# A change to a kernel

A Trainium2 kernel in raw Bass. Each change is traced through the code before it is run; then its result is given, and at the end why.

## The inputs

The reference program's inputs, by name, type and shape:

~~~text
x: float32 [256, 1024]
src: int32 [8192]
dst: int32 [8192]
L0_gnn_W_hh: float32 [2048, 1024]
L0_gnn_b_hh: float32 [1024]
L0_gnn_W_oo: float32 [2048, 1024]
L0_gnn_b_oo: float32 [1024]
L0_gnn_W_ho: float32 [2048, 1024]
L0_gnn_b_ho: float32 [1024]
L0_gnn_W_a: float32 [1024, 1]
L0_gnn_b_a: float32 [1]
L0_gnn_W_hn: float32 [2048, 1024]
L0_gnn_b_hn: float32 [1024]
L0_gnn_W_on: float32 [2048, 1024]
L0_gnn_b_on: float32 [1024]
L0_ffn_hasher_w: float32 [32, 1024]
L0_ffn_keys: float32 [256, 32]
L0_ffn_values_down: float32 [256, 1024, 32]
L0_ffn_values_up: float32 [256, 32, 1024]
L0_ffn_scale: float32 [1]
~~~

## The kernel

This version passes the check below. Parts that the changes do not touch are left out, as marked.

~~~python
from contextlib import ExitStack
import concourse.bass as bass
from concourse import mybir
from concourse.alu_op_type import AluOpType as ALU
F32 = mybir.dt.float32
F32R = mybir.dt.float32r
BF16 = mybir.dt.bfloat16
F16 = mybir.dt.float16
I32 = mybir.dt.int32
U32 = mybir.dt.uint32
ACT = mybir.ActivationFunctionType
RMAX = bass.bass_isa.ReduceOp.max
P = 128
N = 256
NT = N // P
D = 1024
C = D // P
HALF = 512
NH = 64
PADN = N + 2 * NH
PADZ = N + NH
E = 8192
ET = E // P
FIRST_TILE = [0, 1, 6, ET]
BATCH = 2 * P
# ... lines 26 to 31 stand in the diff
GX = 16
# ... lines 33 to 39 stand in the diff
NEVER = -3.0e38
BLOCKS = GX * PD // P
def gnn_ffn(nc, x, src, dst, W_hh, b_hh, W_oo, b_oo, W_ho, b_ho, W_a, b_a, W_hn, b_hn, W_on, b_on,
            hasher_w, keys, values_down, values_up, scale, out):
    ctx = ExitStack()
    with ctx:
        def sb(name, shape, dt=F32, where=ctx):
            return where.enter_context(nc.sbuf_tensor(name, shape, dt))
        def sem(name):
            return ctx.enter_context(nc.semaphore(name))
        raw = sb("raw", [P, 2, UNIT])
# ... lines 51 to 56 stand in the diff
        iota = sb("iota", [P, N])
# ... lines 58 to 66 stand in the diff
        peak = sb("peak", [P, ET])
        ex = sb("ex", [P, ET])
# ... lines 69 to 109 stand in the diff
        topi = sb("topi", [P, NT, 8], U32)
        topf = sb("topf", [P, NT, 8])
        tope = sb("tope", [P, NT, 8])
        tsum = sb("tsum", [P, NT, 2])
        route = sb("route", [P, NT, XP])
        rtmp = sb("rtmp", [P, 2, XP])
        act_g = sb("act_g", [P, NT, GX * PD])
        gw = sb("gw", [P, NT, GX * PD])
        gT_hi = sb("gT_hi", [P, BLOCKS, N], F32R)
        gT_lo = sb("gT_lo", [P, BLOCKS, N], F32R)
        ps = ctx.enter_context(nc.psum_tensor("ps", [P, 8 * HALF], F32))
        def bank(b, n=1):
            return ps[:, b * HALF:(b + n) * HALF]
        turned_cn = [[bank(4 * k + 2 * t, 2).rearrange("p (c n) -> p c n", c=C) for t in range(NT)]
                     for k in range(2)]
        high_cn = bank(4, 4).rearrange("p (c n) -> p c n", c=C)
        x_loaded = [sem(f"x_loaded{t}") for t in range(NT)]
        idx_loaded = sem("idx_loaded")
        small_loaded = sem("small_loaded")
        edge_loaded = sem("edge_loaded")
        batch_loaded = [sem(f"batch_loaded{s}") for s in range(2)]
        loaded = [sem(f"loaded{s}") for s in range(2)]
        hi_ready = [sem(f"hi_ready{s}") for s in range(2)]
        lo_ready = [sem(f"lo_ready{s}") for s in range(2)]
        used = [sem(f"used{s}") for s in range(2)]
        consts = sem("consts")
        pool_chain = sem("pool_chain")
        chain = sem("chain")
        var_ready = sem("var_ready")
        root_ready = sem("root_ready")
        norm_ready = sem("norm_ready")
# ... lines 141 to 144 left out
        feat_done = sem("feat_done")
        feathi_ready = sem("feathi_ready")
# ... lines 147 to 149 left out
        smallT = sem("smallT")
        small_ready = sem("small_ready")
# ... lines 152 to 155 left out
        gathered = sem("gathered")
        pen_ready = sem("pen_ready")
        dot_done = sem("dot_done")
        seg_done = sem("seg_done")
        segall_ready = sem("segall_ready")
        peak_done = sem("peak_done")
# ... lines 162 to 168 stand in the diff
        pTn_ready = sem("pTn_ready")
# ... lines 170 to 175 stand in the diff
        sim_done = sem("sim_done")
        top_ready = sem("top_ready")
        tope_ready = sem("tope_ready")
# ... lines 179 to 188 left out
        def rows(w, half, quarter):
# ... lines 190 to 197 left out
        def half(t, s, j, down=False):
            if down:
                return t[:, s, :].rearrange("p (n k) -> p n k", n=GX)[:, :, j * 4 * PD:(j + 1) * 4 * PD]
            return t[:, s, j * UNIT // 2:(j + 1) * UNIT // 2]
        def tokens(t3, c, t):
            return t3[:, c, NH:NH + P] if t == 0 else t3[:, c, 4 * NH:PADN]
        def token_columns(k, t):
            if t == 1:
                return ((4 * NH, 0, P),)
            return ((NH, NH, NH), (2 * NH, 0, NH)) if k == 0 else ((2 * NH, 0, P),)
        block = ctx.enter_context(nc.Block())
        @block.sync
        def _(sp):
            x_v = x.rearrange("(t p) n -> p t n", p=P)
            for t in range(NT):
                sp.dma_start(xt[:, t, :], x_v[:, t, :]).then_inc(x_loaded[t], 16)
            for u in range(WUNITS):
# ... lines 215 to 220 stand in the diff
            sp.dma_start(raw_down, down_v[:, 0:GX, :]).then_inc(loaded[0], 16)
            with sp.Fori(0, NG - 1) as g:
                sp.wait_ge(lo_ready[0], 2 * g + 2 * (SLOT_W + 1))
                sp.dma_start(raw_down, down_v[:, bass.ds((g + 1) * GX, GX), :]).then_inc(loaded[0], 16)
                sp.wait_ge(lo_ready[1], 2 * g + 2 * SLOT_W)
                sp.dma_start(raw_up[1], up_v[:, bass.ds(g * BLOCKS, BLOCKS), :]).then_inc(loaded[1], 16)
            sp.wait_ge(lo_ready[0], 2 * LAST)
            sp.dma_start(raw_up[0], up_v[:, (NG - 1) * BLOCKS:NG * BLOCKS, :]).then_inc(loaded[0], 16)
            out_v = out.rearrange("(t p) n -> p t n", p=P)
            for t in range(NT):
                sp.wait_ge(out_ready, t + 1)
                sp.dma_start(out_v[:, t, :], xt[:, t, :]).then_inc(stored, 16)
            sp.wait_ge(stored, 16 * NT)
        @block.gpsimd
        def _(pool):
            def load_batch(b, s):
                pool.dma_start(idx_b[:, s, 0, :], src[bass.ds(b * BATCH, BATCH)].partition_broadcast(P))\
                    .then_inc(batch_loaded[s], 16)
                pool.dma_start(idx_b[:, s, 1, :], dst[bass.ds(b * BATCH, BATCH)].partition_broadcast(P))\
# ... lines 240 to 242 left out
            made = [0]
            def constant(ins):
                made[0] += 1
# ... lines 246 to 256 stand in the diff
                    constant(nc.gpsimd.memset(T[:, :, at:at + NH].bitcast(F32), 0.0))
            for col, part, base in ((0, 0, NH), (0, NH, 0), (1, 0, P), (1, NH, P + NH)):
                constant(nc.gpsimd.iota(node[part:part + NH, col:col + 1], pattern=[[0, 1]], base=base,
                                        channel_multiplier=1, allow_small_or_imprecise_dtypes=True))
            constant(nc.gpsimd.iota(row_no[:], pattern=[[0, 1]], base=0, channel_multiplier=1,
# ... lines 262 to 268 stand in the diff
                    pool.wait_ge(onehot_ready, 2 * i - 1 + s)
# ... lines 270 to 299 stand in the diff
                    for to, at, w in token_columns(k, t):
                        last = nc.scalar.activation(nT_hi[:, :, to:to + w], turned_cn[k][t][:, :, at:at + w], ACT.Copy)
                    last.then_inc(turned_hi, 1)
            def hi(s, n, first=False, down=False, other=False):
                act.wait_ge(loaded[s], 16 * n + 16)
                for j in range(2):
                    if not first:
                        act.wait_ge(used[s], 2 * n + (0 if other else j - 1))
# ... lines 308 to 314 stand in the diff
                                     bank(4 + 2 * h, 2), ACT.Copy).then_inc(feathi_ready, 1)
            hi(1, 0, first=True)
            turn_hi(0)
# ... lines 318 to 320 left out
            def table_hi(k, h):
                for t in range(NT):
                    if t == 0:
                        act.wait_ge(table_done, 2 * (k - 1) + h + 1)
                    else:
                        act.wait_ge(used[1], 4 * k + 2 * h + 2)
                    act.wait_ge(gathered, FIRST_TILE[k])
                    nc.scalar.activation(tab_hi[:, 2 * h + t, :], bank(4 * h + 2 * t, 2), ACT.Copy)\
# ... lines 329 to 333 left out
                hi(1, 2 * k + 1)
                hi(0, 2 * k + 2)
                table_hi(k, 1)
# ... lines 337 to 342 stand in the diff
            nc.scalar.activation(ex_16[:], ex[:], ACT.Copy).then_inc(ex_ready, 1)
            hi(0, 8)
            hi(1, 8)
            act.wait_ge(paired, ET)
            nc.scalar.activation(pT[:], bank(4, 2).rearrange("p (t n) -> p t n", t=NT)[:, :, 0:N], ACT.Copy)\
                .then_inc(pT_ready, 1)
            act.wait_ge(z_ready, 1)
            nc.scalar.activation(zT_hi[:, :, 0:NH], high_cn[:, :, 0:NH], ACT.Copy)
            nc.scalar.activation(zT_hi[:, :, 2 * NH:PADZ], high_cn[:, :, NH:N], ACT.Copy).then_inc(zhi_ready, 1)
            hi(0, 9)
            hi(1, 9)
            hi(0, SLOT_W, down=True, other=True)
            root(1)
# ... lines 356 to 362 left out
            def silu(g):
                act.wait_ge(used[0], 2 * g + 2 * (SLOT_W + 1))
# ... lines 365 to 380 left out
            hi(0, LAST, other=True)
            gT_hi_part(NG - 1)
        @block.vector
        def _(dve):
            links = [0]
            def link(ins):
                links[0] += 1
                ins.then_inc(chain, 1)
                dve.wait_ge(chain, links[0])
            def lo(s, n, down=False):
                for j in range(2):
                    dve.wait_ge(hi_ready[s], 2 * n + (j + 1))
# ... lines 393 to 418 stand in the diff
                    for to, at, w in token_columns(k, t):
# ... lines 420 to 427 stand in the diff
                    last = nc.vector.tensor_scalar(onehot[:, 1, 2 * a + j, 0:P], idx_b[:, 0, a, 0:P], number, None,
                                                   ALU.is_equal)
            last.then_inc(picker_ready, 1)
            dve.wait_ge(group_loaded, 16)
            nc.vector.tensor_reduce(group_ends[:, 0:1], group_rows, mybir.AxisListType.X, ALU.min)
            link(nc.vector.tensor_reduce(group_ends[:, 1:2], group_rows, mybir.AxisListType.X, ALU.max))
            nc.vector.tensor_scalar(group_ends[:, 2:3], group_ends[:, 0:1], float(P), None, ALU.is_lt)
            link(nc.vector.tensor_scalar(group_ends[:, 3:4], group_ends[:, 1:2], float(P), 2.0, ALU.is_ge, ALU.mult))
            nc.vector.tensor_tensor(group_ends[:, 4:5], group_ends[:, 2:3], group_ends[:, 3:4], ALU.add)
# ... lines 437 to 442 stand in the diff
                nc.vector.tensor_tensor(feat_lo[:, both, :].rearrange("p c e -> p (c e)"), bank(4 + 2 * h, 2),
                                        feat_hi[:, both, :].rearrange("p c e -> p (c e)").bitcast(F32),
                                        ALU.subtract).then_inc(featlo_ready, 1)
# ... lines 446 to 455 stand in the diff
            def table_lo(k, h):
                for t in range(NT):
                    dve.wait_ge(tabhi_ready, 4 * (k - 1) + 2 * h + t + 1)
                    nc.vector.tensor_tensor(tab_lo[:, 2 * h + t, :], bank(4 * h + 2 * t, 2),
                                            tab_hi[:, 2 * h + t, :].bitcast(F32), ALU.subtract)\
                        .then_inc(tablo_ready, 1)
            def make_onehot(b, s, free=True):
                dve.wait_ge(batch_loaded[s], 32 * (b // 2 + 1))
                if free:
                    dve.wait_ge(gathered, 2 * b - 2)
                for a in range(2):
                    for j in range(2):
                        last = nc.vector.tensor_scalar(onehot[:, s, 2 * a + j, :], idx_b[:, s, a, :],
                                                       node[:, j:j + 1], None, ALU.is_equal)
                last.then_inc(onehot_ready, 1)
            def edge_tile(i, q):
                dve.wait_ge(gathered, i + 1)
                nc.vector.scalar_tensor_tensor(out=junk[:], in0=bank(2 * q, 2), scalar=0.0, in1=wa_b[:],
                                               op0=ALU.max, op1=ALU.mult,
                                               accum_out=logit[:, bass.ds(i, 1)]).then_inc(dot_done, 1)
                if not isinstance(i, int) or i:
                    dve.wait_ge(seg_done, i)
                nc.vector.tensor_scalar(pen[:], iota[:], idx_col[:, 1, bass.ds(i, 1)], NEVER,
                                        ALU.not_equal, ALU.mult).then_inc(pen_ready, 1)
                dve.wait_ge(pen_ready, i + 1)
                dve.wait_ge(dot_done, i + 1)
                nc.vector.scalar_tensor_tensor(out=segmax[:], in0=pen[:], scalar=logit[:, bass.ds(i, 1)],
                                               in1=segmax[:], op0=ALU.add, op1=ALU.max).then_inc(seg_done, 1)
# ... lines 484 to 486 left out
            dve.wait_ge(small_ready, 1)
            dve.wait_ge(edge_loaded, 32)
# ... lines 489 to 501 left out
            def loop_onehot(it, s):
                dve.wait_ge(batch_loaded[s], 32 * it + 128)
                dve.wait_ge(gathered, 4 * it + 2 * s + 10)
# ... lines 505 to 518 left out
            def edge_peak(i, s):
                nc.vector.scalar_tensor_tensor(out=junk2[:, s, :], in0=iota[:], scalar=idx_col[:, 1, bass.ds(i, 1)],
                                               in1=segall[:], op0=ALU.is_equal, op1=ALU.mult,
                                               accum_out=peak[:, bass.ds(i, 1)]).then_inc(peak_done, 1)
            for s in range(2):
                edge_peak(s, s)
            with dve.Fori(1, ET // 2) as i:
# ... lines 526 to 528 left out
            dve.wait_ge(peak_done, ET)
            link(nc.vector.tensor_scalar(peak[:], peak[:], ba_b[:, 0:1], None, ALU.add))
            link(nc.vector.tensor_scalar(logit[:], logit[:], ba_b[:, 0:1], None, ALU.add))
            nc.vector.tensor_tensor(peak[:], logit[:], peak[:], ALU.subtract).then_inc(diff_ready, 1)
# ... lines 533 to 577 stand in the diff
            dve.wait_ge(sim_done, 1)
            link(nc.vector.tensor_copy(sim[:], bank(2).rearrange("p (t n) -> p t n", t=NT)))
            for t in range(NT):
                last = nc.vector.max(top[:, t, :], sim[:, t, :])
            link(last)
            for t in range(NT):
                nc.vector.tensor_scalar(tope[:, t, TOPK:2 * TOPK], top[:, t, 0:TOPK], top[:, t, 0:1], None,
                                        ALU.subtract)
# ... lines 586 to 588 left out
            link(nc.vector.tensor_copy(topf[:], topi[:]))
            dve.wait_ge(tope_ready, NT)
            link(nc.vector.reciprocal(tsum[:, :, 1], tsum[:, :, 0]))
            for t in range(NT):
# ... lines 593 to 595 left out
                for k in range(1, TOPK):
                    link(nc.vector.tensor_scalar(rtmp[:, t, :], iota[:], topf[:, t, k:k + 1], tope[:, t, k:k + 1],
                                                 ALU.is_equal, ALU.mult))
                    link(nc.vector.tensor_tensor(route[:, t, :], route[:, t, :], rtmp[:, t, :], ALU.add))
            def weigh(g):
                dve.wait_ge(silu_ready, g + 1)
                for t in range(NT):
                    w = route[:, t, bass.ds(g * GX, GX)].unsqueeze(2).to_broadcast([P, GX, PD])
                    last = nc.vector.tensor_tensor(gw[:, t, :].rearrange("p (n w) -> p n w", n=GX),
                                                   act_g[:, t, :].rearrange("p (n w) -> p n w", n=GX), w, ALU.mult)
                last.then_inc(gw_ready, 1)
            def gT_lo_part(g):
                dve.wait_ge(gThi_ready, g + 1)
                nc.vector.tensor_tensor(gT_lo[:].rearrange("p b n -> p (b n)"), bank(6, 2),
# ... lines 610 to 615 stand in the diff
                gT_lo_part(g - 1)
                weigh(g)
                lo(0, g + (SLOT_W + 1), down=True)
                lo(1, g + SLOT_W)
            gT_lo_part(NG - 2)
            weigh(NG - 1)
            lo(0, LAST)
            gT_lo_part(NG - 1)
            for t in range(NT):
                dve.wait_ge(summed, t + 1)
                nc.vector.scalar_tensor_tensor(out=xt[:, t, :], in0=bank(2 * t, 2), scalar=scale_b[:, 0:1],
                                               in1=xt[:, t, :], op0=ALU.mult, op1=ALU.add).then_inc(out_ready, 1)
        @block.tensor
        def _(pe):
            def transpose(o, i):
                k = i.shape[0]
                return nc.tensor.transpose(o, i, ident[0:k, 0:k])
            def turn(k):
                for t in range(NT):
                    pe.wait_ge(norm_ready, k * NT + t + 1)
                    for c in range(C):
# ... lines 637 to 643 stand in the diff
                for c in range(C):
                    for t in range(NT):
                        last = nc.tensor.matmul(bank(4 + 2 * h, 2)[:, c * P:(c + 1) * P],
                                                nf[:, t, :].rearrange("p (q c) -> p c q", c=C)[:, c, :],
                                                onehot[:, 1, 2 * h + t, 0:P].bitcast(F32),
                                                start=t == 0, stop=t == NT - 1)
# ... lines 650 to 670 stand in the diff
                for c in quarters:
                    if first is not None:
                        pe.wait_ge(tablo_ready, 4 * (first - 1) + c + 1)
                    for h in range(2):
                        for part, tab in enumerate((tab_hi, tab_lo)):
                            last = nc.tensor.matmul(bank(2 * q + h), onehot[:, s, c, odd * P:(odd + 1) * P],
                                                    tab[:, c, h * HALF:(h + 1) * HALF],
                                                    start=c == 0 and part == 0,
                                                    stop=c == quarters[-1] and part == 1)
                last.then_inc(gathered, 1)
            def project(k, h):
# ... lines 682 to 689 stand in the diff
                            pe.wait_ge(lo_ready[s], 2 * (2 * k + h) + cc // 2 + 1)
                        c = 4 * s + cc
                        for t in range(NT):
                            for g in range(2):
                                last = three(bank(4 * h + 2 * t + g), tokens(nT_hi, c, t), tokens(nT_lo, c, t),
                                             w_hi[s][:, cc, g * HALF:(g + 1) * HALF],
                                             w_lo[s][:, cc, g * HALF:(g + 1) * HALF],
                                             start=h == 0 and c == 0, stop=c == C - 1)
                            if c == C - 1 and t == 0:
# ... lines 699 to 704 stand in the diff
                    for cc in range(4):
                        if cc % 2 == 0:
                            pe.wait_ge(lo_ready[s], 2 * h + cc // 2 + 1)
                        c = 4 * s + cc
                        for g in range(2):
                            last = three(bank(6 + g), feat_hi[:, C * h + c, :], feat_lo[:, C * h + c, :],
                                         w_hi[s][:, cc, g * HALF:(g + 1) * HALF],
                                         w_lo[s][:, cc, g * HALF:(g + 1) * HALF],
                                         start=h == 0 and c == 0, stop=False)
# ... lines 714 to 721 stand in the diff
            for k in (1, 2):
                if k == 2:
# ... lines 724 to 728 left out
                for i in range(FIRST_TILE[k], min(FIRST_TILE[k + 1], 2 * GROUP)):
# ... lines 730 to 732 left out
                    gather(pair_of(i), (i // 2) % 2, i % 2, first=k if i == FIRST_TILE[k] else None)
# ... lines 734 to 738 left out
            with pe.Fori(0, EG - 2) as it:
                which = pe.value_load(halves[0:1, bass.ds(it + 2, 1)], min_val=1, max_val=3)
# ... lines 741 to 744 left out
                with pe.If(which == 3):
                    gather_group(it, (0, 1, 2, 3))
# ... lines 747 to 770 stand in the diff
            new_nodes(nT_hi, nT_lo, own, 13, True)
            new_nodes(nT_hi, nT_lo, own, 14, False)
# ... lines 773 to 795 stand in the diff
                    last = nc.tensor.matmul(high_cn[:, c, :], nf[:, t, :].rearrange("p (q c) -> p c q", c=C)[:, c, :],
# ... lines 797 to 803 stand in the diff
            new_nodes(zT_hi, zT_lo, messages, 19, False, stop=True)
            turn(1)
            pe.wait_ge(turned_lo, 2 * NT)
            for c in range(C):
                for part, aT in enumerate((nT_hi, nT_lo)):
                    last = nc.tensor.matmul(bank(1)[0:PD, 0:N], hashT[:, c, :], aT[:, c, 2 * NH:PADN].bitcast(F32),
                                            start=c == 0 and part == 0, stop=c == C - 1 and part == 1)
            last.then_inc(hT_done, 1)
            pe.wait_ge(hT_copied, 1)
            for t in range(NT):
                last = nc.tensor.matmul(bank(2)[:, t * N:(t + 1) * N], hT_sb[:, t * P:(t + 1) * P], keysT[:],
# ... lines 815 to 818 left out
            def down(g):
                for c in range(C):
                    if c % 4 == 0:
                        pe.wait_ge(lo_ready[0], 2 * g + (2 * SLOT_W + c // 4 + 1))
                    for t in range(NT):
                        cols = slice((2 + 2 * t) * NH, (4 + 2 * t) * NH)
                        last = three(bank(4 + t), nT_hi[:, c, cols], nT_lo[:, c, cols],
                                     down_hi[:, c, :, :], down_lo[:, c, :, :], start=c == 0, stop=c == C - 1)
                    if c % 4 == 3:
                        last.then_inc(used[0], 1)
# ... lines 829 to 841 left out
            def up(g):
                pe.wait_ge(gTlo_ready, g + 1)
                for b in range(BLOCKS):
                    if b % 2 == 0:
                        pe.wait_ge(lo_ready[1], 2 * g + (2 * SLOT_W + b // 2 + 1))
                    for t in range(NT):
                        last = up_block(1, b, t)
                    if b % 2 == 1:
                        last.then_inc(used[1], 1)
# ... lines 851 to 860 left out
            pe.wait_ge(lo_ready[0], 2 * LAST + 2)
# ... lines 862 to 883 left out
~~~

## The check

Each version is built for the chip and then run in the instruction-level simulator with its race detector on. The run must end, and the outputs must be finite and agree with the reference within bounds. A version can fail by a data race, a semaphore race, a deadlock, NaN or inf, wrong values, a read of memory that it has not written, or a refusal by the build. The simulator fills memory that was never written with NaN and refuses most reads of bytes that still belong to an earlier tile. The race detector takes semaphore waits and drains, with what follows from them, as order. Queue order serves between TensorE's matmuls and transposes, except in the row-tile case below; on another engine it does not order a compute instruction's write after an earlier compute instruction's read, whatever the distance. It also counts as data races, when nothing orders them, two engines on one PSUM bank and 32-partition quadrant, reads included; two matmuls from different row tiles of one tiling mode into one bank and quadrant; and two Pool instructions in which different Q7 cores both read or both write the same 16 partitions, the cores being counted from each operand's start partition. A wait on an engine's compute instruction covers its earlier compute instructions. Most reads of SBUF or PSUM bytes last written under another tensor's name are refused, padding included.

## Change 1, to the kernel above

~~~diff
--- before.py
+++ after.py
@@ -26,6 +26,9 @@
 NB = E // BATCH
 GROUP = 4
 EG = ET // GROUP
+OB = 4
+HEAD_START = 4
+POOL_TILES = 40
 XP = 256
 PD = 32
 TOPK = 4
@@ -33,7 +36,7 @@
 NG = XP // GX
 UNIT = 4096
 WUNITS = 20
-POOL_UNITS = [(0, 7), (1, 7), (0, 8)]
+POOL_UNITS = [(0, 7), (1, 7)]
 SLOT_W = WUNITS // 2
 LAST = SLOT_W + NG
 EPS = 1e-5
@@ -51,6 +54,7 @@
         whi = sb("whi", [P, 2, UNIT], F32R)
         wlo = sb("wlo", [P, 2, UNIT], F32R)
         xt = sb("xt", [P, NT, D])
+        wa_b = xt[:, 1, :]
         nf = sb("nf", [P, NT, D])
         nT_hi = sb("nT_hi", [P, C, PADN], F32R)
         nT_lo = sb("nT_lo", [P, C, PADN], F32R)
@@ -58,9 +62,10 @@
         node = sb("node", [P, 2])
         row_no = sb("row_no", [P, 1])
         ident = sb("ident", [P, P])
-        ones = sb("ones", [P, P])
-        sel = sb("sel", [5, 5, P])
-        bias = sb("bias", [5, D])
+        sel = sb("sel", [5, 5, P], F32R)
+        sel_ones = sb("sel_ones", [5, 1])
+        bias_hi = sb("bias_hi", [5, D], F32R)
+        bias_lo = sb("bias_lo", [5, D], F32R)
         segmax = sb("segmax", [P, N])
         segall = sb("segall", [P, N])
         logit = sb("logit", [P, ET])
@@ -69,41 +74,45 @@
         ex_16 = sb("ex_16", [P, ET], F16)
         ex_hi = sb("ex_hi", [P, ET])
         ex_lo = sb("ex_lo", [P, ET])
+        src_neg = sb("src_neg", [P, ET])
         idx_col = sb("idx_col", [P, 2, ET])
-        hashT = sb("hashT", [P, C, PD])
-        keysT = sb("keysT", [PD, XP])
         scale_b = sb("scale_b", [P, 1])
         ba_b = sb("ba_b", [P, 1])
         stats = sb("stats", [P, NT, 2, 6])
         mv = sb("mv", [P, NT, 2])
-        ln = sb("ln", [P, 6, NT])
+        ln = sb("ln", [P, 5, NT])
         with ExitStack() as early:
             idx_rows = sb("idx_rows", [ET, 2, P], I32, early)
             idx_rowf = sb("idx_rowf", [ET, 2, P], F32, early)
-            hash_w = sb("hash_w", [PD, D], F32, early)
             group_ends = sb("group_ends", [EG, 5], F32, early)
-            keys_n = sb("keys_n", [P, NT, PD], F32, early)
+            bias = sb("bias", [5, D], F32, early)
         halves = sb("halves", [1, EG], I32)
         with ExitStack() as edge:
             tab_hi = sb("tab_hi", [P, 4, D], F32R, edge)
             tab_lo = sb("tab_lo", [P, 4, D], F32R, edge)
             onehot = sb("onehot", [P, 2, 4, BATCH], F32R, edge)
             idx_b = sb("idx_b", [P, 2, 2, BATCH], I32, edge)
-            wa_b = sb("wa_b", [P, D], F32, edge)
             junk = sb("junk", [P, D], BF16, edge)
             pen = sb("pen", [P, N], F32, edge)
         group_rows = junk[0:EG, :].bitcast(I32)
         feat_hi = tab_hi[:, 2:4, :].rearrange("p a (c e) -> p (a c) e", e=P)
         feat_lo = tab_lo[:, 2:4, :].rearrange("p a (c e) -> p (a c) e", e=P)
+        ones = sb("ones", [P, P])
+        hash_w = sb("hash_w", [PD, D])
+        hashT = sb("hashT", [P, C, PD])
+        keys_n = sb("keys_n", [P, NT, PD])
+        keysT = sb("keysT", [PD, XP])
         with ExitStack() as late:
+            pT = sb("pT", [P, NT, N], F32, late)
+            rden = sb("rden", [P, N], F32, late)
+            with ExitStack() as pairs:
+                junk2 = sb("junk2", [P, 2, N], F32, pairs)
+                iota16 = sb("iota16", [P, N], F16, pairs)
+                distance = sb("distance", [P, 2, N], F16, pairs)
+                oh_src = sb("oh_src", [P, ET, N], F16, pairs)
+                oh_dst = sb("oh_dst", [P, OB, 2, N], F16, pairs)
             zT_hi = sb("zT_hi", [P, C, PADZ], F32R, late)
             zT_lo = sb("zT_lo", [P, C, PADZ], F32R, late)
-            junk2 = sb("junk2", [P, 2, N], F32, late)
-            iota16 = sb("iota16", [P, N], F16, late)
-            oh_src = sb("oh_src", [P, 2, N], F16, late)
-            oh_dst = sb("oh_dst", [P, 2, 2, N], F16, late)
-            pT = sb("pT", [P, NT, N], F32, late)
-            rden = sb("rden", [P, N], F32, late)
         hT_sb = sb("hT_sb", [PD, N])
         sim = sb("sim", [P, NT, XP])
         top = sb("top", [P, NT, 8])
@@ -162,7 +171,17 @@
         diff_ready = sem("diff_ready")
         ex_ready = sem("ex_ready")
         exlo_ready = sem("exlo_ready")
+        row16_ready = sem("row16_ready")
+        src_pool = sem("src_pool")
+        distance_ready = sem("distance_ready")
+        src_act = sem("src_act")
         oh_ready = sem("oh_ready")
+        z_zeroed = sem("z_zeroed")
+        bias_ready = sem("bias_ready")
+        x_again = sem("x_again")
+        hash_loaded = sem("hash_loaded")
+        hash_turned = sem("hash_turned")
+        hash_ready = sem("hash_ready")
         paired = sem("paired")
         pT_ready = sem("pT_ready")
         den_ready = sem("den_ready")
@@ -170,6 +189,7 @@
         z_ready = sem("z_ready")
         zhi_ready = sem("zhi_ready")
         zlo_ready = sem("zlo_ready")
+        nodes_done = sem("nodes_done")
         x2_ready = sem("x2_ready")
         hT_done = sem("hT_done")
         hT_copied = sem("hT_copied")
@@ -215,6 +235,11 @@
                 s, n = u % 2, u // 2
                 if n:
                     sp.wait_ge(lo_ready[s], 2 * n)
+                if u == 16:
+                    sp.wait_ge(seg_done, ET)
+                    sp.dma_start(xt[:, 1, :], x_v[:, 1, :]).then_inc(x_again, 16)
+                    sp.dma_start(hash_w[:], hasher_w).then_inc(hash_loaded, 16)
+                    sp.dma_start(keys_n[:], keys.rearrange("(t p) w -> p t w", p=P)).then_inc(hash_loaded, 16)
                 dst_ap = raw[:, s, :].rearrange("p (c n) -> p c n", c=4)
                 sp.dma_start(dst_ap, unit_source[u]).then_inc(loaded[s], 16)
             sp.wait_ge(lo_ready[0], 2 * SLOT_W)
@@ -246,11 +271,11 @@
                 ins.then_inc(consts, 1)
                 pool.wait_ge(consts, made[0])
             nc.gpsimd.memset(ident[:], 0.0).then_inc(pool_chain, 1)
-            nc.gpsimd.memset(sel[:], 1.0).then_inc(pool_chain, 1)
+            nc.gpsimd.memset(sel_ones[:], 1.0).then_inc(pool_chain, 1)
             pool.wait_ge(pool_chain, 2)
             constant(nc.gpsimd.affine_select(out=ident[:], in_=ident[:], compare_op=ALU.not_equal, fill=1.0,
                                              base=0, pattern=[[-1, P]], channel_multiplier=1))
-            constant(nc.gpsimd.affine_select(out=sel[:], in_=sel[:], compare_op=ALU.is_equal, fill=0.0,
+            constant(nc.gpsimd.affine_select(out=sel[:], in_=sel_ones[:].unsqueeze(2).to_broadcast([5, 5, P]), compare_op=ALU.is_equal, fill=0.0,
                                              base=0, pattern=[[-1, 5], [0, P]], channel_multiplier=1))
             for T in (nT_hi, nT_lo):
                 for at in (0, 3 * NH):
@@ -262,7 +287,6 @@
                                     allow_small_or_imprecise_dtypes=True))
             constant(nc.gpsimd.iota(iota[:], pattern=[[1, N]], base=0, channel_multiplier=0,
                                     allow_small_or_imprecise_dtypes=True))
-            constant(nc.gpsimd.memset(ones[:], 1.0))
             constant(nc.gpsimd.memset(segmax[:], NEVER))
             with pool.Fori(1, NB // 2) as i:
                 for s in range(2):
@@ -270,30 +294,35 @@
                     load_batch(2 * i + s, s)
             pool.wait_ge(seg_done, ET)
             nc.gpsimd.partition_all_reduce(segall[:], segmax[:], P, RMAX).then_inc(segall_ready, 1)
-            pool.wait_ge(gathered, ET)
-            nc.gpsimd.memset(zT_hi[:, :, NH:2 * NH].bitcast(F32), 0.0).then_inc(pool_chain, 1)
-            nc.gpsimd.memset(zT_lo[:, :, NH:2 * NH].bitcast(F32), 0.0).then_inc(pool_chain, 1)
-            nc.gpsimd.tensor_copy(iota16[:], iota[:]).then_inc(pool_chain, 1)
-            for s, n in POOL_UNITS:
-                for j in range(2):
-                    pool.wait_ge(hi_ready[s], 2 * n + j + 1)
-                    nc.gpsimd.tensor_tensor(half(wlo, s, j), half(raw, s, j), half(whi, s, j).bitcast(F32),
-                                            ALU.subtract).then_inc(lo_ready[s], 1)
+            nc.gpsimd.tensor_copy(iota16[:], iota[:]).then_inc(row16_ready, 1)
+            pool.wait_ge(row16_ready, 1)
+            turns = {HEAD_START: POOL_UNITS[0], 2 * HEAD_START: POOL_UNITS[1]}
+            for i in range(POOL_TILES):
+                if i in turns:
+                    s, n = turns[i]
+                    for j in range(2):
+                        pool.wait_ge(hi_ready[s], 2 * n + j + 1)
+                        nc.gpsimd.tensor_tensor(half(wlo, s, j), half(raw, s, j), half(whi, s, j).bitcast(F32),
+                                                ALU.subtract).then_inc(lo_ready[s], 1)
+                nc.gpsimd.tensor_scalar(oh_src[:, i, :], iota16[:], idx_col[:, 0, i:i + 1], None,
+                                        ALU.is_equal).then_inc(src_pool, 1)
+            nc.gpsimd.memset(ones[:], 1.0).then_inc(pool_chain, 1)
+            pool.wait_ge(paired, ET)
+            nc.gpsimd.memset(zT_hi[:, :, NH:2 * NH].bitcast(F32), 0.0).then_inc(z_zeroed, 1)
+            nc.gpsimd.memset(zT_lo[:, :, NH:2 * NH].bitcast(F32), 0.0).then_inc(z_zeroed, 1)
         @block.scalar
         def _(act):
             act.dma_start(group_rows, dst.rearrange("(g n) -> g n", g=EG)).then_inc(group_loaded, 16)
             act.dma_start(idx_rows[:, 0, :], src.rearrange("(t p) -> t p", p=P)).then_inc(idx_loaded, 16)
             act.dma_start(idx_rows[:, 1, :], dst.rearrange("(t p) -> t p", p=P)).then_inc(idx_loaded, 16)
-            act.dma_start(hash_w[:], hasher_w).then_inc(small_loaded, 16)
-            act.dma_start(keys_n[:], keys.rearrange("(t p) w -> p t w", p=P)).then_inc(small_loaded, 16)
             for q, b in enumerate((b_hh, b_oo, b_ho, b_hn, b_on)):
                 act.dma_start(bias[q:q + 1, :], b.rearrange("(a n) -> a n", a=1)).then_inc(small_loaded, 16)
             act.dma_start(scale_b[:], scale.partition_broadcast(P)).then_inc(small_loaded, 16)
-            act.dma_start(wa_b[:], W_a.rearrange("n a -> (n a)").partition_broadcast(P)).then_inc(edge_loaded, 16)
             act.dma_start(ba_b[:], b_a.partition_broadcast(P)).then_inc(edge_loaded, 16)
             def root(k):
-                act.wait_ge(var_ready, k + 1)
-                nc.scalar.activation(ln[:, 1, :], ln[:, 0, :], ACT.Sqrt).then_inc(root_ready, 1)
+                for t in range(NT):
+                    act.wait_ge(var_ready, NT * k + t + 1)
+                    nc.scalar.activation(ln[:, 1, t:t + 1], ln[:, 0, t:t + 1], ACT.Sqrt).then_inc(root_ready, 1)
             def turn_hi(k):
                 for t in range(NT):
                     act.wait_ge(turned, NT * k + t + 1)
@@ -308,7 +337,11 @@
                     nc.scalar.activation(half(whi, s, j, down), half(raw, s, j, down), ACT.Copy)\
                         .then_inc(hi_ready[s], 1)
             root(0)
+            act.wait_ge(norm_ready, NT)
+            act.dma_start(wa_b, W_a.rearrange("n a -> (n a)").partition_broadcast(P)).then_inc(edge_loaded, 16)
             hi(0, 0, first=True)
+            act.wait_ge(small_loaded, 16 * 6)
+            nc.scalar.activation(bias_hi[:], bias[:], ACT.Copy).then_inc(bias_ready, 1)
             for h in range(2):
                 act.wait_ge(feat_done, h + 1)
                 nc.scalar.activation(feat_hi[:, C * h:C * h + C, :].rearrange("p c e -> p (c e)"),
@@ -337,6 +370,17 @@
             hi(1, 6)
             hi(0, 7)
             hi(1, 7)
+            act.wait_ge(row16_ready, 1)
+            def source_rows(n, s):
+                i = n + POOL_TILES
+                nc.scalar.activation(distance[:, s, :], iota16[:], ACT.Abs, bias=src_neg[:, bass.ds(i, 1)])\
+                    .then_inc(distance_ready, 1)
+                act.wait_ge(distance_ready, n + 1)
+                nc.scalar.activation(oh_src[:, bass.ds(i, 1), :].rearrange("p a n -> p (a n)"), distance[:, s, :],
+                                     ACT.Relu, bias=1.0, scale=-1.0).then_inc(src_act, 1)
+            with act.Fori(0, (ET - POOL_TILES) // 2) as m:
+                for s in range(2):
+                    source_rows(2 * m + s, s)
             act.wait_ge(diff_ready, 1)
             nc.scalar.activation(ex[:], peak[:], ACT.Exp).then_inc(ex_ready, 1)
             act.wait_ge(ex_ready, 1)
@@ -393,26 +437,21 @@
                     nc.vector.tensor_tensor(half(wlo, s, j, down), half(raw, s, j, down),
                                             half(whi, s, j, down).bitcast(F32), ALU.subtract)\
                         .then_inc(lo_ready[s], 1)
-            def layer_norm(k):
-                for t in range(NT):
-                    if k == 0:
-                        dve.wait_ge(x_loaded[t], 16)
-                    for j in range(2):
-                        last = nc.vector.bn_stats(stats[:, t, j, :], xt[:, t, j * HALF:(j + 1) * HALF])
+            def layer_norm(k, t):
+                for j in range(2):
+                    last = nc.vector.bn_stats(stats[:, t, j, :], xt[:, t, j * HALF:(j + 1) * HALF])
                 link(last)
-                for t in range(NT):
-                    last = nc.vector.bn_aggr(mv[:, t, :], stats[:, t, :, :].rearrange("p j s -> p (j s)"))
-                link(last)
-                nc.vector.tensor_scalar(ln[:, 0, :], mv[:, :, 1], EPS, None, ALU.add).then_inc(var_ready, 1)
-                dve.wait_ge(root_ready, k + 1)
-                link(nc.vector.reciprocal(ln[:, 2, :], ln[:, 1, :]))
-                link(nc.vector.tensor_tensor(ln[:, 3, :], ln[:, 0, :], ln[:, 2, :], ALU.mult))
-                link(nc.vector.tensor_tensor(ln[:, 4, :], ln[:, 3, :], ln[:, 1, :], ALU.add))
-                link(nc.vector.tensor_scalar(ln[:, 3, :], ln[:, 4, :], 0.5, None, ALU.mult))
-                link(nc.vector.reciprocal(ln[:, 5, :], ln[:, 3, :]))
-                for t in range(NT):
-                    nc.vector.tensor_scalar(nf[:, t, :], xt[:, t, :], mv[:, t, 0:1], ln[:, 5, t:t + 1],
-                                            ALU.subtract, ALU.mult).then_inc(norm_ready, 1)
+                link(nc.vector.bn_aggr(mv[:, t, :], stats[:, t, :, :].rearrange("p j s -> p (j s)")))
+                var, root, inverse, other, rstd = (ln[:, q, t:t + 1] for q in range(5))
+                nc.vector.tensor_scalar(var, mv[:, t, 1:2], EPS, None, ALU.add).then_inc(var_ready, 1)
+                dve.wait_ge(root_ready, NT * k + t + 1)
+                link(nc.vector.reciprocal(inverse, root))
+                link(nc.vector.scalar_tensor_tensor(out=other, in0=inverse, scalar=var, in1=root,
+                                                    op0=ALU.mult, op1=ALU.add))
+                link(nc.vector.tensor_scalar(inverse, other, 0.5, None, ALU.mult))
+                link(nc.vector.reciprocal(rstd, inverse))
+                nc.vector.tensor_scalar(nf[:, t, :], xt[:, t, :], mv[:, t, 0:1], rstd,
+                                        ALU.subtract, ALU.mult).then_inc(norm_ready, 1)
             def turn_lo(k):
                 for t in range(NT):
                     dve.wait_ge(turned_hi, NT * k + t + 1)
@@ -420,8 +459,10 @@
                         last = nc.vector.tensor_tensor(nT_lo[:, :, to:to + w], turned_cn[k][t][:, :, at:at + w],
                                                        nT_hi[:, :, to:to + w].bitcast(F32), ALU.subtract)
                     last.then_inc(turned_lo, 1)
-            layer_norm(0)
-            dve.wait_ge(consts, 14)
+            for t in range(NT):
+                dve.wait_ge(x_loaded[t], 16)
+                layer_norm(0, t)
+            dve.wait_ge(consts, 13)
             dve.wait_ge(batch_loaded[0], 32)
             for a in range(2):
                 for j, number in enumerate((row_no[:, 0:1], node[:, 1:2])):
@@ -437,6 +478,8 @@
             dve.wait_ge(idx_loaded, 32)
             nc.vector.tensor_copy(idx_rowf[:], idx_rows[:]).then_inc(idx_float, 1)
             lo(0, 0)
+            dve.wait_ge(bias_ready, 1)
+            nc.vector.tensor_tensor(bias_lo[:], bias[:], bias_hi[:].bitcast(F32), ALU.subtract).then_inc(bias_ready, 1)
             for h in range(2):
                 dve.wait_ge(feathi_ready, h + 1)
                 both = slice(C * h, C * h + C)
@@ -446,10 +489,9 @@
             lo(1, 0)
             turn_lo(0)
             dve.wait_ge(smallT, 1)
-            nc.vector.tensor_copy(hashT[:].rearrange("p c w -> p (c w)"), bank(4)[:, 2 * ET:2 * ET + C * PD])
             nc.vector.tensor_copy(idx_col[:].rearrange("p a t -> p (a t)"), bank(4)[:, 0:2 * ET])
-            nc.vector.tensor_copy(halves[:], bank(5)[0:1, XP:XP + EG])
-            nc.vector.tensor_copy(keysT[:], bank(5)[0:PD, 0:XP]).then_inc(small_ready, 1)
+            nc.vector.tensor_scalar(src_neg[:], bank(4)[:, 0:ET], -1.0, None, ALU.mult)
+            nc.vector.tensor_copy(halves[:], bank(5)[0:1, 0:EG]).then_inc(small_ready, 1)
             lo(0, 1)
             lo(1, 1)
             lo(0, 2)
@@ -533,45 +575,46 @@
             dve.wait_ge(ex_ready, 2)
             link(nc.vector.tensor_copy(ex_hi[:], ex_16[:]))
             link(nc.vector.tensor_tensor(ex_lo[:], ex[:], ex_hi[:], ALU.subtract))
-            dve.wait_ge(pool_chain, 5)
             def onehot_rows(i, s):
-                nc.vector.tensor_scalar(oh_src[:, s, :], iota16[:], idx_col[:, 0, bass.ds(i, 1)], None, ALU.is_equal)
                 for part, e in enumerate((ex_hi, ex_lo)):
                     last = nc.vector.tensor_scalar(oh_dst[:, s, part, :], iota16[:], idx_col[:, 1, bass.ds(i, 1)],
                                                    e[:, bass.ds(i, 1)], ALU.is_equal, ALU.mult)
                 last.then_inc(oh_ready, 1)
-            for s in range(2):
+            for s in range(OB):
                 onehot_rows(s, s)
-            with dve.Fori(1, ET // 2) as i:
-                for s in range(2):
-                    dve.wait_ge(paired, 2 * i - 1 + s)
-                    onehot_rows(2 * i + s, s)
-            lo(1, 8)
+            with dve.Fori(1, ET // OB) as i:
+                for s in range(OB):
+                    dve.wait_ge(paired, OB * i + (s - OB + 1))
+                    onehot_rows(OB * i + s, s)
             dve.wait_ge(den_ready, 1)
             link(nc.vector.tensor_scalar(rden[:], bank(6)[:, 0:N], 1e-30, None, ALU.max))
             link(nc.vector.reciprocal(rden[:], rden[:]))
             for t in range(NT):
                 last = nc.vector.tensor_tensor(pT[:, t, :], pT[:, t, :], rden[:], ALU.mult)
             last.then_inc(pTn_ready, 1)
+            lo(0, 8)
+            dve.wait_ge(hash_turned, 1)
+            nc.vector.tensor_copy(hashT[:].rearrange("p c w -> p (c w)"), bank(7)[:, 0:C * PD])
+            nc.vector.tensor_copy(keysT[:], bank(7)[0:PD, XP:2 * XP]).then_inc(hash_ready, 1)
             dve.wait_ge(zhi_ready, 1)
             nc.vector.tensor_tensor(zT_lo[:, :, 0:NH], high_cn[:, :, 0:NH], zT_hi[:, :, 0:NH].bitcast(F32),
                                     ALU.subtract)
             nc.vector.tensor_tensor(zT_lo[:, :, 2 * NH:PADZ], high_cn[:, :, NH:N],
                                     zT_hi[:, :, 2 * NH:PADZ].bitcast(F32), ALU.subtract).then_inc(zlo_ready, 1)
+            lo(1, 8)
             lo(0, 9)
             lo(1, 9)
             lo(0, SLOT_W, down=True)
-            dve.wait_ge(used[1], 2 * SLOT_W)
-            for t in range(NT):
-                last = nc.vector.scalar_tensor_tensor(out=xt[:, t, :], in0=bank(2 * t, 2), scalar=0.0,
-                                                      in1=xt[:, t, :], op0=ALU.max, op1=ALU.add)
-            last.then_inc(x2_ready, 1)
-            dve.wait_ge(x2_ready, 1)
-            layer_norm(1)
-            dve.wait_ge(norm_ready, 2 * NT)
-            for t in range(NT):
-                last = nc.vector.tensor_tensor(xt[:, t, :], xt[:, t, :], nf[:, t, :], ALU.add)
-            link(last)
+            dve.wait_ge(x_again, 16)
+            for t in range(NT):
+                if t == 0:
+                    dve.wait_ge(nodes_done, 1)
+                else:
+                    dve.wait_ge(used[1], 2 * SLOT_W)
+                nc.vector.scalar_tensor_tensor(out=xt[:, t, :], in0=bank(2 * t, 2), scalar=0.0,
+                                               in1=xt[:, t, :], op0=ALU.max, op1=ALU.add).then_inc(x2_ready, 1)
+                dve.wait_ge(x2_ready, t + 1)
+                layer_norm(1, t)
             turn_lo(1)
             dve.wait_ge(hT_done, 1)
             nc.vector.tensor_copy(hT_sb[:], bank(1)[0:PD, 0:N]).then_inc(hT_copied, 1)
@@ -610,6 +653,8 @@
                                         gT_hi[:].rearrange("p b n -> p (b n)").bitcast(F32), ALU.subtract)\
                     .then_inc(gTlo_ready, 1)
             weigh(0)
+            for t in range(NT):
+                nc.vector.tensor_tensor(xt[:, t, :], xt[:, t, :], nf[:, t, :], ALU.add)
             lo(0, SLOT_W + 1, down=True)
             lo(1, SLOT_W)
             with dve.Fori(1, NG - 1) as g:
@@ -637,7 +682,7 @@
                         last = transpose(turned_cn[k][t][:, c, :],
                                          nf[:, t, :].rearrange("p (q c) -> p c q", c=C)[:, c, :])
                     last.then_inc(turned, 1)
-            pe.wait_ge(consts, 14)
+            pe.wait_ge(consts, 13)
             pe.wait_ge(norm_ready, NT)
             pe.wait_ge(picker_ready, 1)
             for h in range(2):
@@ -650,21 +695,18 @@
                 last.then_inc(feat_done, 1)
             turn(0)
             pe.wait_ge(idx_float, 1)
-            pe.wait_ge(small_loaded, 16 * 8)
             pe.wait_ge(featlo_ready, 1)
             for a in range(2):
                 transpose(bank(4)[:, a * ET:(a + 1) * ET], idx_rowf[:, a, :])
-            for c in range(C):
-                transpose(bank(4)[:, 2 * ET + c * PD:2 * ET + (c + 1) * PD],
-                          hash_w[:].rearrange("w (q c) -> w c q", c=C)[:, c, :])
-            transpose(bank(5)[0:1, XP:XP + EG], group_ends[:, 4:5])
-            for t in range(NT):
-                last = transpose(bank(5)[0:PD, t * P:(t + 1) * P], keys_n[:, t, :])
-            last.then_inc(smallT, 1)
+            transpose(bank(5)[0:1, 0:EG], group_ends[:, 4:5]).then_inc(smallT, 1)
             def three(o, a_hi, a_lo, b_hi, b_lo, start, stop):
                 nc.tensor.matmul(o, a_hi, b_hi, start=start, stop=False)
                 nc.tensor.matmul(o, a_lo, b_hi, start=False, stop=False)
                 return nc.tensor.matmul(o, a_hi, b_lo, start=False, stop=stop)
+            def add_bias(o, rows, g, start=True, stop=False):
+                cols = slice(g * HALF, (g + 1) * HALF)
+                nc.tensor.matmul(o, rows, bias_hi[:, cols], start=start, stop=False)
+                return nc.tensor.matmul(o, rows, bias_lo[:, cols], start=False, stop=stop)
             w_hi = [whi[:, s, :].rearrange("p (c n) -> p c n", c=4) for s in range(2)]
             w_lo = [wlo[:, s, :].rearrange("p (c n) -> p c n", c=4) for s in range(2)]
             def gather(q, s, odd, quarters=(0, 1, 2, 3), first=None):
@@ -682,8 +724,7 @@
                 if h == 1:
                     for t in range(NT):
                         for g in range(2):
-                            nc.tensor.matmul(bank(4 + 2 * t + g), sel[:, k, :], bias[:, g * HALF:(g + 1) * HALF],
-                                             start=True, stop=False)
+                            add_bias(bank(4 + 2 * t + g), sel[:, k, :], g)
                 for s in range(2):
                     for cc in range(4):
                         if cc % 2 == 0:
@@ -699,6 +740,7 @@
                                 last.then_inc(table_done, 1)
                         if cc % 2 == 1:
                             last.then_inc(used[s], 1)
+            pe.wait_ge(bias_ready, 2)
             pe.wait_ge(featlo_ready, 2)
             for h in range(2):
                 for s in range(2):
@@ -714,8 +756,7 @@
                         if cc % 2 == 1:
                             last.then_inc(used[s], 1)
             for g in range(2):
-                last = nc.tensor.matmul(bank(6 + g), sel[:, 0, :], bias[:, g * HALF:(g + 1) * HALF],
-                                        start=False, stop=True)
+                last = add_bias(bank(6 + g), sel[:, 0, :], g, start=False, stop=True)
             last.then_inc(gathered, 1)
             pe.wait_ge(turned_lo, NT)
             pe.wait_ge(small_ready, 1)
@@ -747,24 +788,23 @@
             pe.wait_ge(dot_done, ET)
             sel_cols = sel[:].rearrange("q b n -> q (b n)")
             for t, first in enumerate((3 * P + NH, 4 * P)):
-                for half in range(2):
-                    nc.tensor.matmul(bank(2 * t + half), sel_cols[:, first:first + P],
-                                     bias[:, half * HALF:(half + 1) * HALF], start=True, stop=False)
+                for g in range(2):
+                    add_bias(bank(2 * t + g), sel_cols[:, first:first + P], g)
             def new_nodes(aT_hi, aT_lo, columns, u, first_kind, stop=False):
                 s = u % 2
-                for cc in range(4):
-                    if cc % 2 == 0:
-                        pe.wait_ge(lo_ready[s], 2 * (u // 2) + cc // 2 + 1)
-                    c = 4 * s + cc
-                    for t in range(1 if first_kind else NT):
-                        at = columns[0] if first_kind else columns[1 + t]
-                        for g in range(2):
-                            last = three(bank(2 * t + g), aT_hi[:, c, at:at + P], aT_lo[:, c, at:at + P],
-                                         w_hi[s][:, cc, g * HALF:(g + 1) * HALF],
-                                         w_lo[s][:, cc, g * HALF:(g + 1) * HALF],
-                                         start=False, stop=stop and c == C - 1)
-                    if cc % 2 == 1:
-                        last.then_inc(used[s], 1)
+                for j in range(2):
+                    pe.wait_ge(lo_ready[s], 2 * (u // 2) + j + 1)
+                    for t, at in enumerate(columns[:1] if first_kind else columns[1:]):
+                        for cc in (2 * j, 2 * j + 1):
+                            c = 4 * s + cc
+                            for g in range(2):
+                                last = three(bank(2 * t + g), aT_hi[:, c, at:at + P], aT_lo[:, c, at:at + P],
+                                             w_hi[s][:, cc, g * HALF:(g + 1) * HALF],
+                                             w_lo[s][:, cc, g * HALF:(g + 1) * HALF],
+                                             start=False, stop=stop and c == C - 1)
+                        if stop and j == 1 and t == 0:
+                            last.then_inc(nodes_done, 1)
+                    last.then_inc(used[s], 1)
             own = (2 * NH, 0, 4 * NH)
             messages = (0, NH, 3 * NH)
             new_nodes(nT_hi, nT_lo, own, 12, True)
@@ -773,23 +813,38 @@
             new_nodes(nT_hi, nT_lo, own, 15, False)
             def pair(i, s, start=False, stop=False):
                 pe.wait_ge(oh_ready, i + 1)
+                rows = oh_src[:, bass.ds(i, 1), :].rearrange("p a n -> p (a n)")
                 for t in range(NT):
                     for part in range(2):
-                        last = nc.tensor.matmul(bank(4 + t)[:, 0:N], oh_src[:, s, t * P:(t + 1) * P],
+                        last = nc.tensor.matmul(bank(4 + t)[:, 0:N], rows[:, t * P:(t + 1) * P],
                                                 oh_dst[:, s, part, :], start=start and part == 0,
                                                 stop=stop and part == 1)
                 last.then_inc(paired, 1)
-            pair(0, 0, start=True)
-            pair(1, 1)
-            with pe.Fori(1, ET // 2 - 1) as i:
-                for s in range(2):
-                    pair(2 * i + s, s)
-            pair(ET - 2, 0)
-            pair(ET - 1, 1, stop=True)
+            for s in range(OB):
+                pe.wait_ge(src_pool, s + 1)
+                pair(s, s, start=s == 0)
+            with pe.Fori(1, POOL_TILES // OB) as m:
+                pe.wait_ge(src_pool, OB * m + OB)
+                for s in range(OB):
+                    pair(OB * m + s, s)
+            pe.wait_ge(src_act, ET - POOL_TILES)
+            with pe.Fori(POOL_TILES // OB, ET // OB - 1) as m:
+                for s in range(OB):
+                    pair(OB * m + s, s)
+            for s in range(OB):
+                pair(ET - OB + s, s, stop=s == OB - 1)
             pe.wait_ge(pT_ready, 1)
+            pe.wait_ge(pool_chain, 3)
             for t in range(NT):
                 last = nc.tensor.matmul(bank(6)[:, 0:N], ones[:], pT[:, t, :], start=t == 0, stop=t == NT - 1)
             last.then_inc(den_ready, 1)
+            pe.wait_ge(hash_loaded, 32)
+            for c in range(C):
+                transpose(bank(7)[:, c * PD:(c + 1) * PD], hash_w[:].rearrange("w (q c) -> w c q", c=C)[:, c, :])
+            for t in range(NT):
+                last = transpose(bank(7)[0:PD, XP + t * P:XP + (t + 1) * P], keys_n[:, t, :])
+            last.then_inc(hash_turned, 1)
+            pe.wait_ge(hash_ready, 1)
             pe.wait_ge(pTn_ready, 1)
             for c in range(C):
                 for t in range(NT):
@@ -797,7 +852,7 @@
                                             pT[:, t, :], start=t == 0, stop=t == NT - 1)
             last.then_inc(z_ready, 1)
             pe.wait_ge(zlo_ready, 1)
-            pe.wait_ge(pool_chain, 5)
+            pe.wait_ge(z_zeroed, 2)
             new_nodes(zT_hi, zT_lo, messages, 16, True)
             new_nodes(zT_hi, zT_lo, messages, 17, True)
             new_nodes(zT_hi, zT_lo, messages, 18, False)
~~~

### Trace

1. The diff, hunk by hunk.
 - Constants: `OB`, `HEAD_START`, `POOL_TILES`; `POOL_UNITS` loses (0,8).
 - Tensors: `wa_b` becomes a view of `xt[:, 1, :]`; `sel` becomes F32R, fed from `sel_ones`; `bias_hi`/`bias_lo` and `src_neg` are new; `bias` moves into `early`; `ones`, `hash_w`, `hashT`, `keys_n`, `keysT` move over the edge buffers; `oh_src` holds 64 tiles, `oh_dst` 4; `zT` lies over `pairs`.
 - New semaphores.
 - SP: x, hash and keys loads at u=16.
 - Pool: one-hots, `ones`, late `zT` zeroing.
 - ACT: per-tile `root`, late `wa_b` load, `bias_hi`, `source_rows`.
 - DVE: per-tile layer norm, `bias_lo`, four-slot `onehot_rows`, `lo(0, 8)`, hash copies, per-tile x2, moved `xt + nf`.
 - PE: `add_bias`, reordered `new_nodes`, new `pair` loops, hash transposes in bank 7.

2. Space, in bytes per partition. raw/whi/wlo 98304, xt/nf 16384, nT 24576: 139264. From iota through halves, padded, brings 156192. The late peak is ones 512 + hash_w 4096 + hashT 1024 + keys_n 256 + keysT 1024 + pT 2048 + rden 1024 + junk2 2048 + iota16 512 + distance 1024 + oh_src 32768 + oh_dst 4096 = 50432. Total 206624, against about 212992 usable by the Trainium skill's SBUF page. It fits, with about 6 KiB spare.

3. Constants. The `constant` calls are ident, sel, four T memsets, four node iotas, row_no, iota, segmax: 13, matching both `wait_ge(consts, 13)`. `pool_chain` gets two, then `ones` makes 3, and PE waits for 3. `sel` is written from F32 ones by `affine_select` into F32R. All operands start at partition 0, and `pool_chain` 2 precedes the read.

4. Bias. Five rows plus scale give 96 on `small_loaded`, and ACT waits for 96. ACT raises `bias_ready` to 1, DVE waits 1 and raises it to 2, PE waits 2 before the feature matmuls. Does `bias`, lying over `tab_hi` quarters 0 and 1, get overwritten early? `table_hi` waits `table_done`, which PE raises after `bias_ready` 2, so both readers are finished. `scale_b` no longer has the PE wait, but ACT's wait for 96 passes to DVE through `bias_ready`.

5. `wa_b` in `xt`. ACT waits `norm_ready` 2, after both nf reads, then loads it. `ba_b` and `wa_b` give 32, which DVE awaits before the edge tiles. SP reloads x after `seg_done` 64, whose last tile waited `dot_done` 64. DVE waits `x_again` before x2. Could SP's hold at u=16 stall the edges? Gathers need units 0 to 11, and 12 and 13 through the queues of ACT and DVE; SP issues all of these before u=16, so no cycle forms.

6. Layer norm. In trip 0, DVE raises `var_ready` 1, ACT answers `root_ready` 1, then 2 and 2. For k=1 the values are 3 and 4. `inverse` is rewritten only after a `link` behind its reader. ACT blocks in `root(1)` until x2, but `hi(1, 9)` and `hi(0, SLOT_W, ...)` precede it and DVE's matching `lo` calls precede x2, so unit 19 can finish.

7. Overlays over the edge buffers. Pool writes `iota16` and `oh_src` after `seg_done` 64, hence after every gather and every DVE read of `junk` or `pen`. ACT waits `row16_ready`. SP's hash and keys loads follow the same `seg_done`. DVE lost `wait_ge(pool_chain, 5)`: who orders `iota16` now? DVE waits `ex_ready` 2, raised by ACT after its `row16_ready` wait. Ordered.

8. `distance` has two slots and no explicit wait on the reader. Is the Abs of n=2 into slot 0 after the Relu read of n=0? Between them stands `act.wait_ge(distance_ready, 2)` on Abs n=1, which is later on ACT than Relu 0, so the wait covers that read. The last trip, n=23, writes tile 63 and `src_act` reaches 24 = 64 − 40, PE's value.

9. Pairs. PE takes tiles 0–3 with `src_pool` 1..4, m=1 waits 8, m=9 waits 40 for tiles 36–39. Then m=10..14 gives 40–59, and 60–63 close. DVE at i=1, s=0 waits `paired` 1 before refilling slot 0; at i=15, s=3 it waits 60 before tile 63. The counts agree. Pool's i=4 stop waits `hi_ready[0]` 15 and 16 for unit 14; ACT's `hi(0, 7)` needs PE's unit 12, issued before any pair. No loop of waits appears.

10. Mixed raisers of `lo_ready[0]`. Pool makes 15 and 16. DVE's `lo(0, 8)` waits `hi_ready` 17, whose ACT pass needs the load of unit 16, which SP issues after `lo_ready[0]` 16. Ordered. Slot 1 follows the same way through u=17.

11. Bank 7. Hash transposes fill columns 0–255, keys 256–511. DVE may meanwhile read bank 6, a different bank. PE waits `hash_ready` and `pTn_ready` before z matmuls enter banks 4–7. DVE's `lo(0, 8)` ahead of the copies needs `hi(0, 8)`, which ACT does before waiting on `paired`.

12. zT over `pairs`. Pool zeroes after `paired` 64, which PE reaches only after `oh_ready`, `src_pool` 40 and `src_act` 24, so every reader of `iota16`, `distance` and `oh_src` is done. All three column spans of both tensors are written before `z_zeroed` 2 and `zlo_ready` release PE.

13. The end. `nodes_done` follows the t=0 part of unit 19, the last writer of banks 0 and 1; DVE reads those while PE writes banks 2 and 3. `used` is still raised twice per unit. Moved `xt + nf`: nf is covered through `norm_ready`, PE's `turned`, and `turned_hi`. The later `lo` increments, awaited by PE before `summed`, cover the add before the final read.

14. Operands. `activation(..., ACT.Relu, bias=1.0, scale=-1.0)` and F16 `tensor_scalar` on Pool touch SBUF only, legal for both engines. Distances up to 255 are exact in F16, so the one-hots are exact. The hi/lo bias loses only a tiny remainder.

15. Weighing. No fault survived. The riskiest new access is the reuse of `distance`, closed by `act.wait_ge(distance_ready, n + 1)`; remaining doubt is builder acceptance of the F32R `affine_select` and the constant bias. The forecast is a pass.

Verdict before the run: it passes the check (chance of passing: 77 in 100).

### Result

The version passed the check.

## Why change 1 passed

A near version failed with a data race:

~~~text
RaceCondition: Single-core race (core 0)
WRITE(tab_hi) without proper synchronization with prior op READ(bias) which is Activation instruction #16, but this WRITE is only synchronized with Activation instructions through #12.
Prior Instruction I-278 : ACT Activation wait:S[small_loaded]>=96 out=[dt.float32r@bias_hi_set:[[1024, 5], [1, 1024]]] in=[dt.float32@bias_set:[[1024, 5], [1, 1024]], 0, 1, 0] func=ActivationFunctionType.Copy  update:S[bias_ready]++1
[cut]
~~~

From that version to this one:

~~~diff
--- before.py
+++ after.py
@@ -64,4 +64,5 @@
         ident = sb("ident", [P, P])
         sel = sb("sel", [5, 5, P], F32R)
+        sel_ones = sb("sel_ones", [5, 1])
         bias_hi = sb("bias_hi", [5, D], F32R)
         bias_lo = sb("bias_lo", [5, D], F32R)
@@ -82,5 +83,4 @@
         ln = sb("ln", [P, 5, NT])
         with ExitStack() as early:
-            sel_ones = sb("sel_ones", [5, 5, P], F32, early)
             idx_rows = sb("idx_rows", [ET, 2, P], I32, early)
             idx_rowf = sb("idx_rowf", [ET, 2, P], F32, early)
@@ -276,5 +276,5 @@
             constant(nc.gpsimd.affine_select(out=ident[:], in_=ident[:], compare_op=ALU.not_equal, fill=1.0,
                                              base=0, pattern=[[-1, P]], channel_multiplier=1))
-            constant(nc.gpsimd.affine_select(out=sel[:], in_=sel_ones[:], compare_op=ALU.is_equal, fill=0.0,
+            constant(nc.gpsimd.affine_select(out=sel[:], in_=sel_ones[:].unsqueeze(2).to_broadcast([5, 5, P]), compare_op=ALU.is_equal, fill=0.0,
                                              base=0, pattern=[[-1, 5], [0, P]], channel_multiplier=1))
             for T in (nT_hi, nT_lo):
~~~

The riskiest place is `bias`, which lies in `early` under the later edge buffers. `halves` (64 bytes) follows where `early` began, so, if tensors are laid out in order, `tab_hi` starts 64 bytes in. `feat_hi` is `tab_hi[:, 2:4, :]`, starting 64 + 8192 = 8256 bytes in.

Here `early` holds `idx_rows` and `idx_rowf` (1024 each), `group_ends` (20, padded to 32) and `bias` (4096). `bias` spans 2080 to 6176, below `feat_hi`. Only quarters 0 and 1 cover it, and `table_hi` writes those after `table_done`, which follows `pe.wait_ge(bias_ready, 2)`.

In the near version `sel_ones` was `[5, 5, P]` in `early`, 2560 bytes, so `bias` spanned 4640 to 8736 and ran 480 bytes into `feat_hi`. The message names READ(bias) by I-278, the `bias_hi` activation, against a WRITE(tab_hi); likely the `feat_hi` activation, which waits only on `feat_done`, not on `bias_ready`. DVE's `bias_lo` read had no order against that write either (not run as a pair).

The line that prevents it is `sel_ones = sb("sel_ones", [5, 1])`, outside `early`, expanded by `to_broadcast`. The rule comes from the message and the check: on an engine other than TensorE, queue order does not order a compute instruction's write after an earlier compute instruction's read.

On a chip. No chip run of this version is shown, and a pass in the simulator leaves that open.

The trace in hindsight. The forecast was right. Step 4 came nearest: it placed `bias` over quarters 0 and 1 and closed `table_hi` with `bias_ready` 2. The recount confirms that placement, but the step gave no bytes and never set `bias` against the earlier writer, `feat_hi` in quarters 2 and 3, so the deciding margin (6176 against 8256) was not shown.

The recount gives 206624 bytes, 13 constants, `src_act` 24 and `paired` 60.

The pass settles, for the build and the simulator, both doubts of step 15: the `affine_select` into F32R and the constant `bias=1.0`. Step 13 rests partly on left-out lines for the order before the final `xt` read.

To carry over. When a tensor is added to or resized in a scope whose space is reused, recompute the byte span of its neighbours against each later tensor, and check that the first writer there waits for the last reader.
